# A change to a kernel

A Trainium2 kernel in Tile for eight cores. Each change is traced through the code before it is run; then its result is given, and at the end why.

## The reference

~~~python
import numpy as np
import jax
import jax.numpy as jnp
def _softmax(x, axis=-1):
    return jax.nn.softmax(x, axis=axis)
def _gelu(x):
    return jax.nn.gelu(x, approximate=True)
def _silu(x):
    return jax.nn.silu(x)
def _sigmoid(x):
    return jax.nn.sigmoid(x)
def _layernorm(x, axis=-1, eps=1e-05):
    m = jnp.mean(x, axis=axis, keepdims=True)
    v = jnp.var(x, axis=axis, keepdims=True)
    return (x - m) / jnp.sqrt(v + eps)
def _scatter_add(tgt, idx, src, axis=0):
    return tgt.at[idx].add(src)
def _segment_sum(src, seg, n):
    return jax.ops.segment_sum(src, seg, n)
kernel_name = 'mk_seq_postln_d1_jaxref_r4_ce4fcf'
def setup_float32(seed: int=0):
    np.random.seed(seed)
    _w = jnp.asarray
    def _L0_attn_setup():
        import jax, jax.numpy as jnp
        import numpy as np
        B, N, D = (2, 512, 256)
        H, FD, HD = (16, 16, 64)
        ENC = 128
        EPS = 1e-12
        RD = 4.0
        RRD = 2.0
        R2 = float(np.sqrt(2.0))
        def taylor_exp(x):
            x2 = (x[..., :, None] * x[..., None, :]).reshape(*x.shape[:-1], FD * FD) / R2
            return jnp.concatenate([jnp.ones_like(x[..., :1]), x / RRD, x2 / RD], axis=-1)
        key = jax.random.key(0)
        ks = jax.random.split(key, 7)
        s = 1.0 / np.sqrt(D)
        x = jax.random.normal(ks[0], (B, N, D), dtype=jnp.float32)
        Wq = jax.random.normal(ks[1], (H * FD, D), dtype=jnp.float32) * s
        Wk = jax.random.normal(ks[2], (H * FD, D), dtype=jnp.float32) * s
        Wv = jax.random.normal(ks[3], (H * HD, D), dtype=jnp.float32) * s
        Wk_enc = jax.random.normal(ks[4], (H * FD, D), dtype=jnp.float32) * s
        Wv_enc = jax.random.normal(ks[5], (H * HD, D), dtype=jnp.float32) * s
        Wout = jax.random.normal(ks[6], (D, H * HD), dtype=jnp.float32) * s
        return {'x': x, 'Wq': Wq, 'Wk': Wk, 'Wv': Wv, 'Wk_enc': Wk_enc, 'Wv_enc': Wv_enc, 'Wout': Wout}
    _L0_attn_in = _L0_attn_setup()
    def _L0_ffn_setup():
        import jax, jax.numpy as jnp
        import numpy as np
        E, H, I = (8, 256, 1024)
        B, S = (4, 512)
        key = jax.random.key(0)
        k0, k1, k2, k3 = jax.random.split(key, 4)
        s = 0.02
        return {'hidden_states': jax.random.normal(k0, (B, S, H), dtype=jnp.float32), 'w1': jax.random.normal(k1, (E, H, I), dtype=jnp.float32) * s, 'b1': jnp.zeros((E, I), dtype=jnp.float32), 'w2': jax.random.normal(k2, (E, I, H), dtype=jnp.float32) * s, 'b2': jnp.zeros((E, H), dtype=jnp.float32), 'wr': jax.random.normal(k3, (H, E), dtype=jnp.float32) * s, 'br': jnp.zeros((E,), dtype=jnp.float32)}
    _L0_ffn_in = _L0_ffn_setup()
    _d = {'L0_attn_x': _L0_attn_in['x'], 'L0_attn_Wq': _L0_attn_in['Wq'], 'L0_attn_Wk': _L0_attn_in['Wk'], 'L0_attn_Wv': _L0_attn_in['Wv'], 'L0_attn_Wk_enc': _L0_attn_in['Wk_enc'], 'L0_attn_Wv_enc': _L0_attn_in['Wv_enc'], 'L0_attn_Wout': _L0_attn_in['Wout'], 'L0_ffn_w1': _L0_ffn_in['w1'], 'L0_ffn_b1': _L0_ffn_in['b1'], 'L0_ffn_w2': _L0_ffn_in['w2'], 'L0_ffn_b2': _L0_ffn_in['b2'], 'L0_ffn_wr': _L0_ffn_in['wr'], 'L0_ffn_br': _L0_ffn_in['br']}
    _x0 = _d['L0_attn_x']
    _d['L0_attn_x'] = jax.random.normal(jax.random.fold_in(jax.random.key(0), 1), (8, 512, 256), dtype=_x0.dtype)
    del _x0
    return _d
def reference_float32(L0_attn_x, L0_attn_Wq, L0_attn_Wk, L0_attn_Wv, L0_attn_Wk_enc, L0_attn_Wv_enc, L0_attn_Wout, L0_ffn_w1, L0_ffn_b1, L0_ffn_w2, L0_ffn_b2, L0_ffn_wr, L0_ffn_br):
    def _L0_attn_ref(x, Wq, Wk, Wv, Wk_enc, Wv_enc, Wout):
        import jax, jax.numpy as jnp
        import numpy as np
        B, N, D = (2, 512, 256)
        H, FD, HD = (16, 16, 64)
        ENC = 128
        EPS = 1e-12
        RD = 4.0
        RRD = 2.0
        R2 = float(np.sqrt(2.0))
        def taylor_exp(x):
            x2 = (x[..., :, None] * x[..., None, :]).reshape(*x.shape[:-1], FD * FD) / R2
            return jnp.concatenate([jnp.ones_like(x[..., :1]), x / RRD, x2 / RD], axis=-1)
        b, n, _ = x.shape
        q = (x @ Wq.T).reshape(b, n, H, FD).transpose(0, 2, 1, 3)
        k = (x @ Wk.T).reshape(b, n, H, FD).transpose(0, 2, 1, 3)
        v = (x @ Wv.T).reshape(b, n, H, HD).transpose(0, 2, 1, 3)
        x_enc = x[:, :ENC]
        k_enc = (x_enc @ Wk_enc.T).reshape(b, ENC, H, FD).transpose(0, 2, 1, 3)
        v_enc = (x_enc @ Wv_enc.T).reshape(b, ENC, H, HD).transpose(0, 2, 1, 3)
        k_enc_f = taylor_exp(k_enc)
        q_f = taylor_exp(q)
        k_f = taylor_exp(k)
        A_qk = jnp.einsum('bhnd,bhmd->bhnm', q_f, k_f)
        A_qk = jnp.tril(A_qk)
        y1 = jnp.einsum('bhnm,bhme->bhne', A_qk, v)
        A_qk2 = jnp.einsum('bhnd,bhmd->bhnm', q_f, k_enc_f)
        y2 = jnp.einsum('bhnm,bhme->bhne', A_qk2, v_enc)
        k_state = k_enc_f.sum(axis=2, keepdims=True) + jnp.cumsum(k_f, axis=2)
        z = 1.0 / ((q_f * k_state).sum(axis=-1) + EPS)
        out = (y1 + y2) * z[..., None]
        out = out.transpose(0, 2, 1, 3).reshape(b, n, H * HD)
        return out @ Wout.T
    def _L0_ffn_ref(hidden_states, w1, b1, w2, b2, wr, br):
        import jax, jax.numpy as jnp
        import numpy as np
        E, H, I = (8, 256, 1024)
        B, S = (4, 512)
        b, s, h = hidden_states.shape
        x = hidden_states.reshape(-1, h)
        logits = x @ wr + br
        probs = jax.nn.softmax(logits, axis=-1)
        top_p, top_i = jax.lax.top_k(probs, 2)
        gate = top_p[:, 0] / (top_p[:, 0] + top_p[:, 1])
        top1 = top_i[:, 0]
        out = jnp.zeros_like(x)
        n_experts = w1.shape[0]
        for e in range(n_experts):
            hmid = jax.nn.gelu(x @ w1[e] + b1[e], approximate=False)
            hout = hmid @ w2[e] + b2[e]
            mask = top1 == e
            out = out + jnp.where(mask[:, None], hout * gate[:, None], 0.0)
        return out.reshape(b, s, h)
    x = L0_attn_x
    x = _layernorm(x + _L0_attn_ref(x, L0_attn_Wq, L0_attn_Wk, L0_attn_Wv, L0_attn_Wk_enc, L0_attn_Wv_enc, L0_attn_Wout), axis=-1)
    x = _layernorm(x + _L0_ffn_ref(x, L0_ffn_w1, L0_ffn_b1, L0_ffn_w2, L0_ffn_b2, L0_ffn_wr, L0_ffn_br), axis=-1)
    return x
_drawn_inputs = setup_float32
def setup_float32(seed=0):
    import zlib
    import numpy as np
    out = dict(_drawn_inputs(seed))
    spreads = {'L0_ffn_b1': (0.0, 0.409), 'L0_ffn_b2': (0.0, 0.1), 'L0_ffn_br': (0.0, 0.1)}
    factors = {}
    for name, (base, spread) in spreads.items():
        noise = np.random.default_rng([zlib.crc32(name.encode()), seed]).standard_normal(out[name].shape)
        drawn = base * np.exp(spread * noise) if base else spread * noise
        out[name] = jnp.asarray(drawn.astype(out[name].dtype))
    for name, factor in factors.items():
        out[name] = (out[name] * factor).astype(out[name].dtype)
    return out
def setup_inputs():
    return {k: jnp.asarray(v).astype(jnp.bfloat16) for k, v in setup_float32(0).items()}
def reference(**inputs):
    out = reference_float32(**{k: v.astype(jnp.float32) for k, v in inputs.items()})
    return jax.tree.map(lambda v: v.astype(jnp.bfloat16), out)
~~~

## The kernel

This version passes the check below.

~~~python
from collections import deque
import concourse.bass as bass
from concourse import mybir
from concourse.masks import make_identity
from concourse.replica_groups import PhysicalAddress, get_dma_mask_from_physical, logical_to_physical_core_id
DT = mybir.dt
AF = mybir.ActivationFunctionType
ALU = mybir.AluOpType
BF = DT.bfloat16
F32 = DT.float32
AX = mybir.AxisListType
P = 128
NT = 4
D = 256
H = 16
HD = 64
E = 8
I = 1024
def input_shard_spec():
    return {"L0_attn_x": (("core_a", "core_b", "hbm"), None, None)}
def kernel(tc, ins, outs):
    nc = tc.nc
    out = outs[0]
    from contextlib import ExitStack
    with ExitStack() as st:
        cp = st.enter_context(tc.tile_pool(name="const", bufs=1))
        wk = st.enter_context(tc.tile_pool(name="work", bufs=2))
        body(tc, nc, ins, out, cp, wk)
def body(tc, nc, ins, out, cp, wk):
    with tc.manual_schedule(engines={mybir.EngineType.PE, mybir.EngineType.Activation, mybir.EngineType.DVE}):
        with tc.tile_pool(name="psum", bufs=1, space=bass.MemoryType.PSUM) as ps:
            ctx = attention(tc, nc, ins, cp, wk, ps)
        with tc.tile_pool(name="psum2", bufs=1, space=bass.MemoryType.PSUM) as ps:
            ffn(tc, nc, out, cp, wk, ps, **ctx)
def attention(tc, nc, ins, cp, wk, ps):
    V, S, G, T = nc.vector, nc.scalar, nc.gpsimd, nc.tensor
    x_d = ins["L0_attn_x"]
    g = lambda n: ins["L0_" + n][:]
    def ct(shape, dt, name):
        return cp.tile(shape, dt, name=name)
    uid = [0]
    def psS(dt=F32, shape=None):
        uid[0] += 1
        return ps.tile(shape or [P, 1024], dt, name=f"S{uid[0]}", tag="S", bufs=2)
    def psY(dt=F32, shape=None):
        uid[0] += 1
        return ps.tile(shape or [P, 512], dt, name=f"Y{uid[0]}", tag="Y", bufs=3)
    def psM(dt=F32, shape=None):
        uid[0] += 1
        return ps.tile(shape or [P, 512], dt, name=f"M{uid[0]}", tag="M", bufs=1)
    warm = ct([P, 512], BF, "warm")
    wsc = ct([P, 8], F32, "wsc")
    def keep_warm(n, w=512):
        p_ = psY()
        for _ in range(n):
            T.matmul(p_[:, 0:w], lhsT=warm[:, 0:P], rhs=warm[:, 0:w], start=True, stop=True, skip_group_check=True)
    V.memset(warm[:], 0.0)
    hm = ct([P, 8], F32, "hm")
    V.memset(hm[:], 1.0)
    G.affine_select(hm[:], hm[:], pattern=[[-16, 8]], compare_op=ALU.is_ge, fill=0.0, base=0, channel_multiplier=1)
    G.affine_select(hm[:], hm[:], pattern=[[16, 8]], compare_op=ALU.is_ge, fill=0.0, base=15, channel_multiplier=-1)
    ident = ct([P, P], BF, "ident")
    make_identity(nc, ident[:])
    ones = ct([P, 512], BF, "ones")
    V.memset(ones[:], 1.0)
    tris = ct([P, P], BF, "tris")
    G.affine_select(tris[:], ones[:, 0:P], pattern=[[1, P]], compare_op=ALU.is_ge, fill=0.0, base=-1, channel_multiplier=-1)
    mhalf = ct([P, 1], F32, "mhalf")
    V.memset(mhalf[:], -0.5)
    iota_h = ct([P, 512], DT.float16, "iota_h")
    G.iota(iota_h[:], pattern=[[1, 512]], base=1, channel_multiplier=0, allow_small_or_imprecise_dtypes=True)
    iota8 = ct([P, E], F32, "iota8")
    S.activation(wsc[:], warm[:, 0:8], AF.Gelu)
    xT = ct([P, 2, 512], BF, "xT")
    wqT = ct([P, 2, D], BF, "wqT")
    wkT = ct([P, 2, D], BF, "wkT")
    wkeT = ct([P, 2, D], BF, "wkeT")
    wvT = ct([P, 2, 1024], BF, "wvT")
    wveT = ct([P, 2, 1024], BF, "wveT")
    WO = ct([P, 8, 272], BF, "WO")
    for d_, s_ in ((xT, x_d[0]), (wqT, g("attn_Wq")), (wkT, g("attn_Wk")), (wkeT, g("attn_Wk_enc")),
                   (wveT, g("attn_Wv_enc")), (wvT, g("attn_Wv")), (WO[:, :, 0:256], g("attn_Wout"))):
        nc.sync.dma_start_transpose(out=d_[:, :, :], in_=s_)
    wo = ct([P, 2, 1024], BF, "wo")
    nc.sync.dma_start(out=wo[:], in_=g("attn_Wout").rearrange("(t p) d -> p t d", p=P))
    w1 = [ct([P, 2, I], BF, f"w1_{e}") for e in range(E)]
    w2 = [ct([P, 8, D], BF, f"w2_{e}") for e in range(E)]
    for e in range(E):
        nc.sync.dma_start(out=w1[e][:], in_=g("ffn_w1")[e].rearrange("(k p) i -> p k i", p=P))
        nc.sync.dma_start(out=w2[e][:], in_=g("ffn_w2")[e].rearrange("(k p) d -> p k d", p=P))
    wr = ct([P, 2, E], BF, "wr")
    nc.scalar.dma_start(out=wr[:], in_=g("ffn_wr").rearrange("(t p) e -> p t e", p=P))
    br_p = ct([P, E], BF, "br_p")
    G.memset(br_p[:], 0.0)
    nc.scalar.dma_start(out=br_p[0:1, :], in_=g("ffn_br").rearrange("(o e) -> o e", o=1))
    b1_p = ct([P, I], BF, "b1_p")
    G.memset(b1_p[:], 0.0)
    nc.scalar.dma_start(out=b1_p[0:E, :], in_=g("ffn_b1"))
    b2_r = ct([P, E, D], BF, "b2_r")
    G.memset(b2_r[:], 0.0)
    nc.scalar.dma_start(out=b2_r[0:1, :, :], in_=g("ffn_b2").rearrange("(o e) d -> o e d", o=1))
    keep_warm(7)
    qf = ct([P, 2, 512], BF, "qf")
    kT = ct([P, 2, 512], BF, "kT")
    keT = ct([P, 2, P], BF, "keT")
    qm = [wk.tile([P, 8, 512], BF, name=f"qm{t}", tag="big") for t in range(2)]
    def proj_qk(w_, t, n_):
        p_ = psY()
        for dk in range(2):
            T.matmul(p_[:, 0:n_], lhsT=w_[:, dk, t * P:(t + 1) * P], rhs=xT[:, dk, 0:n_], start=dk == 0, stop=dk == 1)
        return p_[:, 0:n_]
    def mask_q(t):
        for h in range(8):
            V.tensor_scalar(qm[t][:, h, :], qf[:, t, :], hm[:, h:h + 1], None, ALU.mult)
    qp = [proj_qk(wqT, t, 512) for t in range(2)]
    V.tensor_copy(qf[:, 0, :], qp[0])
    S.copy(qf[:, 1, :], qp[1])
    mask_q(0)
    for t in range(2):
        S.copy(kT[:, t, :], proj_qk(wkT, t, 512))
    for t in range(2):
        S.copy(keT[:, t, :], proj_qk(wkeT, t, P))
    V.tensor_scalar(iota8[:], iota_h[:, 0:E], -1.0, None, ALU.add)
    vt = [ct([P, H, 65], BF, f"v{m}") for m in range(5)]
    for m in range(5):
        G.memset(vt[m][:, :, 64:65], 1.0)
    def v_half(m, hf):
        def f():
            p_ = psY()
            w_, tt = (wveT, 0) if m == 0 else (wvT, m - 1)
            for dk in range(2):
                T.matmul(p_[:], lhsT=xT[:, dk, tt * P:(tt + 1) * P], rhs=w_[:, dk, hf * 512:(hf + 1) * 512],
                         start=dk == 0, stop=dk == 1)
            S.copy(vt[m][:, 8 * hf:8 * hf + 8, 0:64], p_[:].rearrange("p (h e) -> p h e", e=64))
        return f
    every = ct([P, 8, NT, D], BF, "every")
    G.memset(every[:], 0.0)
    IW = ct([P, 2, 264], BF, "IW")
    lc = ct([P, 2, E], F32, "lc")
    def wout_prep():
        p_ = psM()
        for k in range(8):
            for dk in range(2):
                T.matmul(p_[:, k * E:(k + 1) * E], lhsT=wo[:, dk, k * P:(k + 1) * P], rhs=wr[:, dk, :], start=dk == 0, stop=dk == 1)
        for dk in range(2):
            T.matmul(p_[:, 64:72], lhsT=ones[:, 0:P], rhs=wr[:, dk, :], start=dk == 0, stop=dk == 1)
        T.matmul(p_[:, 72:80], lhsT=ones[:, 0:P], rhs=br_p[:], start=True, stop=True)
        V.tensor_copy(WO[:, :, 256:264], p_[:, 0:64].rearrange("p (k e) -> p k e", e=E))
        V.tensor_copy(lc[:], p_[:, 64:80].rearrange("p (k e) -> p k e", e=E))
    G.memset(IW[:], 0.0)
    for dk in range(2):
        G.tensor_copy(IW[:, dk, dk * P:(dk + 1) * P], ident[:])
        G.tensor_copy(IW[:, dk, 256:264], wr[:, dk, :])
    b1T = ct([P, 8, E], F32, "b1T")
    def b1_prep():
        p_ = psM()
        for m in range(8):
            T.matmul(p_[:, m * E:(m + 1) * E], lhsT=b1_p[:, m * P:(m + 1) * P], rhs=ident[:, 0:E], start=True, stop=True)
        V.tensor_copy(b1T[:], p_[:, 0:64].rearrange("p (k e) -> p k e", e=E))
    yn = [wk.tile([P, 1024], BF, name=f"yn{j}", tag="yn", bufs=2) for j in range(NT)]
    x1 = ct([P, NT, D], F32, "x1")
    x1b = ct([P, NT, D], BF, "x1b")
    oh = ct([P, NT, 2, E], BF, "oh")
    gate = ct([P, NT], F32, "gate")
    dl = ct([P, NT], F32, "dl")
    ORDER = (1, 2, 3, 0)
    fill = deque()
    Atiles, R, N = {}, {}, {}
    NA = 14
    def do_fill(budget):
        while fill and budget > 0:
            c_, f_ = fill.popleft()
            if f_ is not None:
                f_()
            budget -= c_
    def score_unit(j, t, m):
        s_ = psS()
        k_ = keT[:, t, :] if m == 0 else kT[:, t, (m - 1) * P:m * P]
        for q_ in range(2):
            T.matmul(s_[:, q_ * 512:(q_ + 1) * 512], lhsT=k_, rhs=qm[t][:, 4 * q_:4 * q_ + 4, j * P:(j + 1) * P],
                     start=True, stop=True)
        uid[0] += 1
        a_ = wk.tile([P, 8, P], BF, name=f"A{uid[0]}", tag="A", bufs=NA)
        S.activation(a_[:], s_[:].rearrange("p (h n) -> p h n", n=P), AF.Square, bias=1.0, scale=0.25)
        V.tensor_scalar(a_[:], a_[:], 1.0, None, ALU.add)
        if m == j + 1:
            G.affine_select(a_[:], a_[:], pattern=[[0, 8], [1, P]], compare_op=ALU.is_ge, fill=0.0, base=0, channel_multiplier=-1)
        Atiles[(j, t, m)] = a_
    def av_group(j, t, half):
        y_ = psY()
        yv = y_[:, 0:260].rearrange("p (h e) -> p h e", e=65)
        h0 = t * 8 + half * 4
        def head(i_):
            def f():
                for m in range(j + 2):
                    T.matmul(yv[:, i_, :], lhsT=Atiles[(j, t, m)][:, half * 4 + i_, :], rhs=vt[m][:, h0 + i_, :],
                             start=m == 0, stop=m == j + 1, skip_group_check=True)
            return f
        for i_ in range(4):
            fill.append((30 * (j + 2), head(i_)))
        def norm():
            z_ = wk.tile([P, 4], F32, name=f"z{j}_{t}_{half}", tag="z", bufs=4)
            V.tensor_scalar(z_[:], yv[:, :, 64], 2e-12, None, ALU.add)
            V.reciprocal(z_[:], z_[:])
            V.tensor_tensor(yn[j][:, h0 * 64:(h0 + 4) * 64].rearrange("p (h e) -> p h e", e=64), yv[:, :, 0:64],
                            z_[:].unsqueeze(2).broadcast_to([P, 4, 64]), ALU.mult)
        fill.append((0, norm))
    def post(j):
        yT = wk.tile([P, 8, P], BF, name=f"yT{j}", tag="yT", bufs=2)
        def tr():
            t_ = psM(BF, [P, 1024])
            for k in range(8):
                T.transpose(t_[:, k * P:(k + 1) * P], yn[j][:, k * P:(k + 1) * P], ident[:])
            S.copy(yT[:], t_[:].rearrange("p (a b) -> p a b", b=P))
        fill.append((450, tr))
        def proj():
            r_ = psM()
            for dk in range(2):
                T.matmul(r_[:, 0:264], lhsT=xT[:, dk, j * P:(j + 1) * P], rhs=IW[:, dk, :], start=dk == 0, stop=False)
            for k in range(8):
                T.matmul(r_[:, 0:264], lhsT=yT[:, k, :], rhs=WO[:, k, 0:264], start=False, stop=k == 7)
            st_ = wk.tile([P, 6], F32, name=f"st{j}", tag="st", bufs=2)
            mv = wk.tile([P, 2], F32, name=f"mv{j}", tag="mv", bufs=2)
            rs = wk.tile([P, 1], F32, name=f"rs{j}", tag="rs", bufs=2)
            V.bn_stats(st_[:], r_[:, 0:256])
            V.bn_aggr(mv[:], st_[:])
            V.tensor_scalar(rs[:], mv[:, 1:2], 1e-5, None, ALU.add)
            G.tensor_tensor(rs[:], rs[:], mhalf[:], ALU.pow)
            lg = wk.tile([P, E], F32, name=f"lg{j}", tag="lg", bufs=2)
            l2 = wk.tile([P, E], F32, name=f"l2{j}", tag="l2", bufs=2)
            V.tensor_scalar(l2[:], lc[:, 0, :], mv[:, 0:1], None, ALU.mult)
            V.tensor_tensor(lg[:], r_[:, 256:264], l2[:], ALU.subtract)
            R[j] = (r_, mv, rs, lg)
        fill.append((1350, proj))
        def route():
            r_, mv, rs, lg = R[j]
            nm = N[j] = wk.tile([P, 1], F32, name=f"nm{j}", tag="nm", bufs=2)
            mx = wk.tile([P, 8], F32, name=f"mx{j}", tag="mx", bufs=2)
            mi = wk.tile([P, 8], DT.uint32, name=f"mi{j}", tag="mi", bufs=2)
            ef = wk.tile([P, 1], F32, name=f"ef{j}", tag="ef", bufs=2)
            V.scalar_tensor_tensor(lg[:], lg[:], rs[:, 0:1], lc[:, 1, :], ALU.mult, ALU.add)
            V.scalar_tensor_tensor(nm[:], mv[:, 0:1], -1.0, rs[:], ALU.mult, ALU.mult)
            V.max(mx[:], lg[:])
            V.max_index(mi[:], mx[:], lg[:])
            V.tensor_copy(ef[:], mi[:, 0:1])
            V.tensor_scalar(oh[:, j, 0, :], iota8[:], ef[:, 0:1], None, ALU.is_equal)
            V.tensor_scalar(oh[:, j, 1, :], iota8[:], ef[:, 0:1], None, ALU.is_gt)
            S.activation(x1b[:, j, :], r_[:, 0:256], AF.Identity, scale=rs[:, 0:1], bias=nm[:, 0:1])
            V.tensor_tensor(dl[:, j:j + 1], mx[:, 0:1], mx[:, 1:2], ALU.subtract)
        def late():
            r_, mv, rs, lg = R[j]
            V.tensor_scalar(x1[:, j, :], r_[:, 0:256], mv[:, 0:1], rs[:, 0:1], ALU.subtract, ALU.mult)
        def late_act():
            r_, mv, rs, lg = R[j]
            S.activation(x1[:, j, :], r_[:, 0:256], AF.Identity, scale=rs[:, 0:1], bias=N[j][:, 0:1])
        if j != ORDER[-1]:
            fill.append((600, None))
        fill.append((0, route))
        fill.append((0, late if j != ORDER[-1] else late_act))
    for m, hf in ((0, 0), (1, 0), (2, 0), (0, 1), (1, 1), (2, 1)):
        fill.append((530, v_half(m, hf)))
    first = True
    for j in ORDER:
        for t in range(2):
            for m in [*range(1, j + 2), 0]:
                score_unit(j, t, m)
                if first:
                    first = False
                    mask_q(1)
                do_fill(800)
            for half in range(2):
                av_group(j, t, half)
            if j == ORDER[0] and t == 0:
                fill.append((300, wout_prep))
                fill.append((300, b1_prep))
            if j == ORDER[0]:
                for hf in range(2):
                    fill.append((530, v_half(3 + t, hf)))
        post(j)
    do_fill(1e9)
    keep_warm(8)
    rk = psY()
    cn = psY()
    T.matmul(rk[:, 0:32], lhsT=ones[:, 0:P], rhs=warm[:, 0:32], start=True, stop=False, skip_group_check=True)
    for jj in range(NT):
        j = ORDER[jj]
        for k in range(jj + 1, NT):
            T.matmul(rk[:, ORDER[k] * E:(ORDER[k] + 1) * E], lhsT=ones[:, 0:P], rhs=oh[:, j, 0, :], start=False,
                     stop=False, skip_group_check=True)
        T.matmul(cn[:, 0:16], lhsT=ones[:, 0:P], rhs=oh[:, j, :, :], start=jj == 0, stop=jj == NT - 1)
        T.matmul(rk[:, j * E:(j + 1) * E], lhsT=tris[:], rhs=oh[:, j, 0, :], start=False, stop=jj == NT - 1,
                 skip_group_check=True)
    meta = ct([1, 16], DT.int32, "meta")
    cnf = ct([P, 8], F32, "cnf")
    val = ct([P, NT, E], F32, "val")
    V.tensor_scalar(meta[:, 0:8], cn[0:1, 0:8], 1.0, None, ALU.max)
    V.tensor_copy(meta[:, 8:16], cn[0:1, 8:16])
    V.scalar_tensor_tensor(val[:], rk[:, 0:32].rearrange("p (j e) -> p j e", e=E), 1.0, oh[:, :, 0, :], ALU.add, ALU.mult)
    V.tensor_copy(cnf[:], cn[:, 8:16])
    return dict(x1=x1, x1b=x1b, oh=oh, gate=gate, dl=dl, val=val, cnf=cnf, meta=meta, iota_h=iota_h,
                ident=ident, ones=ones, warm=warm, w1=w1, w2=w2, b1T=b1T, b2_r=b2_r, mhalf=mhalf, every=every, NA=NA)
def ffn(tc, nc, out, cp, wk, ps, x1, x1b, oh, gate, dl, val, cnf, meta, iota_h, ident, ones, warm, w1, w2, b1T,
        b2_r, mhalf, every, NA):
    V, S, G, T = nc.vector, nc.scalar, nc.gpsimd, nc.tensor
    uid = [0]
    def ct(shape, dt, name):
        return cp.tile(shape, dt, name=name)
    def psU(dt=F32, shape=None):
        uid[0] += 1
        return ps.tile(shape or [P, 512], dt, name=f"U{uid[0]}", tag="U", bufs=4)
    def psX():
        uid[0] += 1
        return ps.tile([P, 2, 512], F32, name=f"X{uid[0]}", tag="X", bufs=1)
    def psD(dt=F32, shape=None):
        uid[0] += 1
        return ps.tile(shape or [P, 512], dt, name=f"D{uid[0]}", tag="D", bufs=2)
    def counts(eng):
        key = str(eng.engine)[-4:].replace(".", "_")
        cs = [eng.alloc_register(f"cs{i_}_{key}") for i_ in range(3)]
        for r_, v_ in zip(cs, (1, 512, 2)):
            eng.reg_mov(r_, v_)
        r = [eng.alloc_register(f"cnt{i_}_{key}") for i_ in range(E)]
        eng.load(r, meta[0:1, 0:E])
        return cs, r
    def shapes(eng, cs, r, base, pair):
        one, w_, two = cs
        d2 = (w_, two) if pair else (one, one)
        sh = [eng.shape_register(base + e) for e in range(E)]
        for h_ in range(2):
            eng.move_shape(sh[4 * h_:4 * h_ + 4], [[(one, r[4 * h_ + e]), d2, (one, one), (one, one)] for e in range(4)])
        return sh
    cs_v, r_v = counts(V)
    sh_v1 = shapes(V, cs_v, r_v, 0, False)
    cs_p, r_p = counts(T)
    sh_pe = shapes(T, cs_p, r_p, 0, False)
    cs_a, r_a = counts(S)
    sh_a = shapes(S, cs_a, r_a, 0, False)
    def at(shape, name):
        return wk.tile(shape, BF, name=name, tag="A", bufs=NA)
    xes, hts, pes = {}, {}, {}
    pt2 = [at([P, 2, 512], f"PT{s}") for s in range(2)]
    PT = [pt2[s // 2][:, s % 2] for s in range(NT)]
    ysT = ct([P, 2, 1024], BF, "ysT")
    yes = [at([P, 2, 512], f"ye{i_}") for i_ in range(2)]
    pm2 = [at([P, 2, 512], f"Pm{j}") for j in range(2)]
    Pm = [pm2[j // 2][:, j % 2] for j in range(NT)]
    for y_ in yes:
        G.memset(y_[:], 0.0)
    sl8 = ct([P, NT, E], F32, "sl8")
    slot = ct([P, NT], F32, "slot")
    gt = ct([P, NT], F32, "gt")
    def pbuild(e):
        pe_ = wk.tile([P, NT, 512], BF, name=f"pe{e}", tag="pe", bufs=2)
        for j in range(NT):
            V.tensor_scalar(pe_[:, j, :].shape_from_register(sh_v1[e]), iota_h[:].shape_from_register(sh_v1[e]),
                            val[:, j, e:e + 1], None, ALU.is_equal)
        pes[e] = pe_
    def disp(e):
        s_ = psX()
        for k in range(2):
            for j in range(NT):
                T.matmul(s_[:, k, :].shape_from_register(sh_pe[e]), lhsT=x1b[:, j, k * P:(k + 1) * P],
                         rhs=pes[e][:, j, :].shape_from_register(sh_pe[e]), start=j == 0, stop=j == NT - 1)
        xe = wk.tile([P, 2, 512], BF, name=f"xe{e}", tag="xe", bufs=2)
        V.tensor_copy(xe[:].shape_from_register(sh_v2[e]), s_[:].shape_from_register(sh_v2[e]))
        xes[e] = xe
    def up(e, ms):
        if e not in hts:
            hts[e] = wk.tile([P, 8, 512], BF, name=f"ht{e}", tag="big", bufs=2)
        for m in ms:
            s_ = psU()
            o_ = s_[:]
            for k in range(2):
                T.matmul(o_.shape_from_register(sh_pe[e]), lhsT=w1[e][:, k, m * P:(m + 1) * P],
                         rhs=xes[e][:, k, :].shape_from_register(sh_pe[e]), start=k == 0, stop=k == 1)
            S.activation(hts[e][:, m, :].shape_from_register(sh_a[e]), o_.shape_from_register(sh_a[e]), AF.Gelu,
                         bias=b1T[:, m, e:e + 1])
    def down(e):
        ye = yes[e % 2]
        for m2 in range(2):
            p_ = psD()
            o_ = p_[:].shape_from_register(sh_pe[e])
            T.matmul(o_, lhsT=b2_r[:, e, m2 * P:(m2 + 1) * P], rhs=ones[:].shape_from_register(sh_pe[e]), start=True, stop=False)
            for k in range(8):
                T.matmul(o_, lhsT=w2[e][:, k, m2 * P:(m2 + 1) * P], rhs=hts[e][:, k, :].shape_from_register(sh_pe[e]),
                         start=False, stop=k == 7)
            V.tensor_copy(ye[:, m2, :].shape_from_register(sh_v1[e]), p_[:].shape_from_register(sh_v1[e]))
        V.tensor_copy(ysT[:, :, bass.ds(o_dve[e], 512)], ye[:])
    def slots():
        V.tensor_tensor(sl8[:], oh[:, :, 0, :], cnf[:].unsqueeze(1).broadcast_to([P, NT, E]), ALU.mult)
        V.tensor_tensor(sl8[:], sl8[:], val[:], ALU.add)
        V.tensor_reduce(slot[:], sl8[:], AX.X, ALU.add)
        for j in range(NT):
            V.tensor_scalar(Pm[j], iota_h[:], slot[:, j:j + 1], None, ALU.is_equal)
        S.activation(gt[:], dl[:], AF.Tanh, scale=0.5)
        V.tensor_scalar(gate[:], gt[:], 0.5, 0.5, ALU.mult, ALU.add)
    def pt_build(s):
        t_ = psD(BF, [P, 1024])
        for j in range(NT):
            T.transpose(t_[:, j * P:(j + 1) * P], Pm[j][:, s * P:(s + 1) * P], ident[:])
        V.tensor_copy(PT[s], t_[:, 0:512])
    pbuild(0)
    sh_v2 = shapes(V, cs_v, r_v, E, True)
    disp(0)
    pbuild(1)
    ro = [V.alloc_register(f"off{i_}") for i_ in range(E)]
    V.load(ro, meta[0:1, E:2 * E])
    o_dve = [V.snap(x_, min_val=0, max_val=512) for x_ in ro]
    for e in range(E):
        up(e, range(0, 4))
        if e + 1 < E:
            disp(e + 1)
        up(e, range(4, 8))
        if e + 2 < E:
            pbuild(e + 2)
        if e == 0:
            slots()
        if 2 <= e < 2 + NT:
            pt_build(e - 2)
        if e:
            down(e - 1)
    down(E - 1)
    ys = at([P, NT, D], "ys")
    for h_ in range(2):
        t_ = psD(BF, [P, 1024])
        for s in range(2):
            for dk in range(2):
                T.transpose(t_[:, s * 256 + dk * P:s * 256 + (dk + 1) * P], ysT[:, dk, (2 * h_ + s) * P:(2 * h_ + s + 1) * P], ident[:])
        (V.tensor_copy if h_ == 0 else S.copy)(ys[:, 2 * h_:2 * h_ + 2, :], t_[:, 0:512].rearrange("p (s d) -> p s d", d=D))
    mine = [at([P, D], f"mine{j}") for j in range(NT)]
    pst = []
    for j in range(NT):
        p_ = psU()
        for s in range(NT):
            T.matmul(p_[:, 0:256], lhsT=PT[s][:, j * P:(j + 1) * P], rhs=ys[:, s, :], start=s == 0, stop=s == NT - 1)
        pst.append(p_)
    x2s, mvs, rss = {}, {}, {}
    def ln_a(j):
        x2 = x2s[j] = wk.tile([P, D], F32, name=f"x2{j}", tag="x2", bufs=2)
        st_ = wk.tile([P, 6], F32, name=f"st2{j}", tag="st", bufs=2)
        mv = mvs[j] = wk.tile([P, 2], F32, name=f"mv2{j}", tag="mv", bufs=2)
        rs = rss[j] = wk.tile([P, 1], F32, name=f"rs2{j}", tag="rs", bufs=2)
        V.scalar_tensor_tensor(x2[:], pst[j][:, 0:256], gate[:, j:j + 1], x1[:, j, :], ALU.mult, ALU.add)
        V.bn_stats(st_[:], x2[:])
        V.bn_aggr(mv[:], st_[:])
        V.tensor_scalar(rs[:], mv[:, 1:2], 1e-5, None, ALU.add)
        G.tensor_tensor(rs[:], rs[:], mhalf[:], ALU.pow)
    def ln_b(j):
        V.tensor_scalar(mine[j][:], x2s[j][:], mvs[j][:, 0:1], rss[j][:, 0:1], ALU.subtract, ALU.mult)
    ln_a(0)
    for j in range(1, NT):
        ln_a(j)
        ln_b(j - 1)
    ln_b(NT - 1)
    gather(tc, nc, out, mine, every)
def gather(tc, nc, out, mine, every):
    def engines(src, dst):
        mask = get_dma_mask_from_physical(src, dst)
        return mask, bin(mask).count("1")
    with tc.collective(replica_groups=[list(range(8))], shared_outs=[every[:]], sems=NT) as cc:
        for arm in tc.SwitchCoreId([mybir.EngineType.Pool]):
            rank = arm.logical % 8
            base = arm.logical - rank
            phys = [logical_to_physical_core_id(base + r, arm.node_id_4) for r in range(8)]
            root = PhysicalAddress.from_phys(phys[0], node_id=arm.node_id_4)
            if not rank:
                cc.wait_entry_barrier(synchronizes=[])
            for j in range(NT):
                if rank:
                    cc.remote_dma(every[:, rank, j, :], mine[j][:], remote_sem=cc.sems[j], pid=root.pnc,
                                  routing_id=root.rid, dma_engine_mask=engines(phys[rank], phys[0])[0])
                else:
                    cc.wait_inc(cc.sems[j], sum(engines(phys[r], phys[0])[1] for r in range(1, 8)),
                                acquire=[every[:, 1:8, j, :]])
    for j in range(NT):
        nc.scalar.dma_start(out=out[0, j * P:(j + 1) * P, :], in_=mine[j][:])
        nc.sync.dma_start(out=out[1:8, j * P:(j + 1) * P, :].rearrange("r p d -> p r d"), in_=every[:, 1:8, j, :])
~~~

## The check

Each version is built for the chip and then run in the instruction-level simulator with its race detector on. The run must end, and the outputs must be finite and agree with the reference within bounds. A version can fail by a data race, a semaphore race, a deadlock, NaN or inf, wrong values, a read of memory that it has not written, or a refusal by the build. The simulator fills memory that was never written with NaN and refuses most reads of bytes that still belong to an earlier tile. Tile gives a tile its slot at its first write; tiles of one tag take their slots in the order in which the code first writes them, while other ready work may be reordered; a deadlock over slots is found when the kernel is built.

## Change 1, to the kernel above

~~~diff
--- before.py
+++ after.py
@@ -196,15 +196,14 @@
                     T.matmul(yv[:, i_, :], lhsT=Atiles[(j, t, m)][:, half * 4 + i_, :], rhs=vt[m][:, h0 + i_, :],
                              start=m == 0, stop=m == j + 1, skip_group_check=True)
             return f
-        for i_ in range(4):
-            fill.append((30 * (j + 2), head(i_)))
+        items = [(33 * (j + 2), head(i_)) for i_ in range(4)]
         def norm():
             z_ = wk.tile([P, 4], F32, name=f"z{j}_{t}_{half}", tag="z", bufs=4)
             V.tensor_scalar(z_[:], yv[:, :, 64], 2e-12, None, ALU.add)
             V.reciprocal(z_[:], z_[:])
             V.tensor_tensor(yn[j][:, h0 * 64:(h0 + 4) * 64].rearrange("p (h e) -> p h e", e=64), yv[:, :, 0:64],
                             z_[:].unsqueeze(2).broadcast_to([P, 4, 64]), ALU.mult)
-        fill.append((0, norm))
+        return items + [(0, norm)]
     def post(j):
         yT = wk.tile([P, 8, P], BF, name=f"yT{j}", tag="yT", bufs=2)
         def tr():
@@ -212,7 +211,6 @@
             for k in range(8):
                 T.transpose(t_[:, k * P:(k + 1) * P], yn[j][:, k * P:(k + 1) * P], ident[:])
             S.copy(yT[:], t_[:].rearrange("p (a b) -> p a b", b=P))
-        fill.append((450, tr))
         def proj():
             r_ = psM()
             for dk in range(2):
@@ -231,7 +229,6 @@
             V.tensor_scalar(l2[:], lc[:, 0, :], mv[:, 0:1], None, ALU.mult)
             V.tensor_tensor(lg[:], r_[:, 256:264], l2[:], ALU.subtract)
             R[j] = (r_, mv, rs, lg)
-        fill.append((1350, proj))
         def route():
             r_, mv, rs, lg = R[j]
             nm = N[j] = wk.tile([P, 1], F32, name=f"nm{j}", tag="nm", bufs=2)
@@ -253,30 +250,45 @@
         def late_act():
             r_, mv, rs, lg = R[j]
             S.activation(x1[:, j, :], r_[:, 0:256], AF.Identity, scale=rs[:, 0:1], bias=N[j][:, 0:1])
-        if j != ORDER[-1]:
-            fill.append((600, None))
-        fill.append((0, route))
-        fill.append((0, late if j != ORDER[-1] else late_act))
+        return [(530, tr)], [(1350, proj)], [(0, route), (0, late if j != ORDER[-1] else late_act)]
     for m, hf in ((0, 0), (1, 0), (2, 0), (0, 1), (1, 1), (2, 1)):
         fill.append((530, v_half(m, hf)))
-    first = True
+    n_unit = 0
+    ready, done, later = [], [], deque()
     for j in ORDER:
         for t in range(2):
-            for m in [*range(1, j + 2), 0]:
+            for m in [j + 1, *range(1, j + 1), 0]:
                 score_unit(j, t, m)
-                if first:
-                    first = False
+                if n_unit == 0:
                     mask_q(1)
-                do_fill(800)
-            for half in range(2):
-                av_group(j, t, half)
-            if j == ORDER[0] and t == 0:
+                n_unit += 1
+                if n_unit > 3:
+                    do_fill(850)
+                for group in ready:
+                    fill.extend(group)
+                    if later:
+                        fill.extend(later.popleft())
+                if ready:
+                    later.extend(done)
+                    done = []
+                ready = []
+            ready = [av_group(j, t, half) for half in range(2)]
+            if (j, t) == (ORDER[0], 0):
                 fill.append((300, wout_prep))
                 fill.append((300, b1_prep))
             if j == ORDER[0]:
                 for hf in range(2):
                     fill.append((530, v_half(3 + t, hf)))
-        post(j)
+        if j != ORDER[-1]:
+            done = post(j)
+    for group in ready:
+        fill.extend(group)
+        if later:
+            fill.extend(later.popleft())
+    for stage in later:
+        fill.extend(stage)
+    for stage in post(ORDER[-1]):
+        fill.extend(stage)
     do_fill(1e9)
     keep_warm(8)
     rk = psY()
~~~

### Trace

**Step 1, the hunks.**
- `av_group`: heads cost `33 * (j + 2)` instead of 30, and they and `norm` are returned, not appended. Touches tags Y, A, z, yn.
- `post`: `tr`, `proj` and route plus late are returned as three stages; the `(600, None)` spacer goes. `tr` costs 530. Touches tags M, yn, yT, st, mv, rs, lg, l2, nm, mx, mi, ef.
- Driver: m order becomes `[j + 1, *range(1, j + 1), 0]`; fills start at unit 4 with budget 850; groups wait in `ready`, post stages in `done` and `later`.
- Tail: flushes `ready`, `later` and `post(0)`.

No semaphore, DMA, shape or operand changes; the gather and ffn are untouched.

**Step 2, the m order.** j=1 gives [2,1,0], j=2 gives [3,1,2,0], j=3 gives [4,1,2,3,0], j=0 gives [1,0]. Each set is 0..j+1 once, so every `Atiles[(j, t, m)]` that `head` looks up exists. The diagonal test `m == j + 1` still selects key block j via `(m - 1) * P`. The accumulation in `head` still runs m = 0 to j+1 with `start=m == 0`, so the sums are unchanged.

**Step 3, first trips.** Units are numbered 1-3 (1,0), 4-6 (1,1), 7-10 (2,0), 11-14 (2,1), 15-19 (3,0), 20-24 (3,1), 25-26 (0,0), 27-28 (0,1). Write Gjta and Gjtb for the two halves. Units 1-3 run no fill. Does `mask_q(1)` still precede a read of `qm[1]`? It runs after unit 1, and t=1 starts at unit 4, so it does. After unit 3 the queue is six `v_half`, `wout_prep`, `b1_prep`, v(3,0), v(3,1).
- Unit 4: v(0,0), v(1,0) run (850-530-530 < 0); then G10a, G10b join. `later` and `done` are empty.
- Unit 5: v(2,0), v(0,1). Unit 6: v(1,1), v(2,1). Then v(4,0), v(4,1) join, and `done` = post(1).
- Unit 7: `wout_prep`, `b1_prep`, v(3,0). G11a and G11b join before `later.extend(done)`, so post(1) goes into `later` behind them.
- Unit 8: v(3,1), four heads of G10a. Unit 9: norm, G10b, v(4,0). Unit 10: v(4,1), four heads of G11a.

**Step 4, are the v tiles written before the heads?** G10 reads `vt[0..2]`, heads 0-7, from v(0,0), v(1,0), v(2,0) at units 4-5. G11 reads heads 8-15, from units 5-6. G20 reads `vt[3]`, written at units 7 and 8; G30 reads `vt[4]`, from units 9-10. All producers come earlier in program order. `WO[:, :, 256:264]` and `lc` are written at unit 7, ahead of `proj` of 1.

**Step 5, middle trips.**
- Unit 11: norm of G11a, then G11b complete; queue empty. Then G20a, tr1, G20b, proj1 join; `later` = [route1].
- Unit 12: G20a 528, norm, tr1 (322-530 < 0). Unit 13: G20b, proj1. Unit 14 finds nothing.
- Unit 15: G21a, route1 with late, G21b join; then `later` = post(2).
- Unit 16: G21a, norm, route1, late1, three heads of G21b. Unit 17: the last head and norm.
- Unit 20: G30a, tr2, G30b, proj2 join. Unit 21: G30a (660), norm, tr2. Unit 22: G30b, proj2.

Does tr1 read `yn[1]` before all four of its norms? G11b's norm is at unit 11, tr1 at unit 12: complete. G21b ends at unit 17, before tr2 at unit 21.

**Step 6, last trips.** Unit 25 adds G31a, route2, G31b; `later` = post(3). Unit 26: G31a, norm, route2, late2, two heads of G31b. Unit 27: the two other heads and norm, then G00a, tr3, G00b, proj3 join, leaving route3 in `later`. Unit 28: G00a, norm, tr3, one head of G00b. The tail adds G01a, route3, G01b, then tr0, proj0, route0. Nothing is lost: `done` is empty at the end, since `post` for j=3 moved to `later` at unit 25 and `post(ORDER[-1])` is called separately. `do_fill(1e9)` drains everything, so `oh`, `x1`, `x1b`, `dl` are written for all four j.

**Step 7, can the A tag with 14 slots jam?** PE, Activation and DVE follow code order, so a slot whose readers are coded later than the waiting write could be a cycle. Delaying the heads makes this the serious question. At unit 7 seven tiles are live. At unit 8 all of 1-8 are live; G10b finishes at unit 9, but its fill follows score 9, so live is 9 there. At score 10, tiles 4-10 are live, 7. At score 11, 8. G11b then frees 4-6. Score 12 has 6 live, score 13 has 7, and G20b there frees 7-10. Score 15 has 5. At score 17 tiles 11-17 count 7. At score 22 tiles 15-22 count 8. At score 27 tiles 20-27 count 8. The maximum is 9 of 14, so no wait on a later reader arises. In ffn, the tag is reused after all heads are issued.

**Step 8, tag M with one slot.** `r_` is held from proj to late. The next M writer is the next j's `tr`. Order: wout, b1, tr1, proj1, route1/late1, tr2, proj2, route2/late2, tr3, proj3, route3/late3, tr0, proj0. The FIFO `later` keeps route before the next tr: route1 is at unit 16, tr2 at 21; route3 is queued after G01a, tr0 after G01b. Each tr's `t_` is consumed by `S.copy` at once. No cycle.

**Step 9, tags Y, yn and small tiles.** `y_` is made by `psY()` at the call but takes its slot at its first head. Groups run one after another, with only tr, route or proj between, so at most one or two of 3 Y slots are held. For yn with `bufs=2`, first writes go 1, 2, 3, 0. yn3 is first written in unit 21's norm, after tr1 at unit 12. yn0 is first written at unit 28, after tr2 at unit 21. Both find a released slot. st, mv, rs, lg, l2 carry only one j from proj to late, and `N[j]` likewise. z lives within `norm`.

**Step 10, hazards in PSUM.** Four heads share one bank, and each `start=True` clears the bank's bits. The Trainium skill's PSUM page says this breaks only a group still open; each head closes before the next begins, and data stay. Other work between a group's heads (score matmuls) writes S banks. `norm` reads after the fourth head, tracked by dependency. S has two slots, each freed by its own Square activation, so unfilled units 1-3 simply wait.

**Step 11, Python objects.** `post` returns a tuple of lists; `later.extend(done)` takes the stages, `fill.extend(...)` takes (cost, function) pairs. `j`, `t`, `half` are parameters, so the delayed closures bind properly.

**Step 12, weighing.** The change reorders issue and leaves values alone. The riskiest access is the write of `a_` under `bufs=NA` with delayed readers, closed by the peak of 9 from `do_fill(850)`; next is M's single slot, closed by `later.popleft()` in FIFO order. No fault was found, and a pass is forecast.

Verdict before the run: it passes the check (chance of passing: 95 in 100).

### Result

The version passed the check.

## Why change 1 passed

A near version produced NaN or inf:

~~~text
concourse.bass_interp.WorkerFailure: Worker process crashed during simulation: 1 (exit code 1), 2 (exit code 1), 3 (exit code 1), 4 (exit code 1), 5 (exit code 1), 6 (exit code 1), 7 (exit code 1), 8 (exit code 1)
Worker 1 raised bass_rust.NonfiniteError: M48_466 has 32768 nan elements, 25%
(The other workers' errors are in this exception's `raised`, and on stderr.)
~~~

From that version to this one:

~~~diff
--- before.py
+++ after.py
@@ -255,5 +255,5 @@
         fill.append((530, v_half(m, hf)))
     n_unit = 0
-    ready, later = [], deque()
+    ready, done, later = [], [], deque()
     for j in ORDER:
         for t in range(2):
@@ -269,4 +269,7 @@
                     if later:
                         fill.extend(later.popleft())
+                if ready:
+                    later.extend(done)
+                    done = []
                 ready = []
             ready = [av_group(j, t, half) for half in range(2)]
@@ -278,5 +281,5 @@
                     fill.append((530, v_half(3 + t, hf)))
         if j != ORDER[-1]:
-            later.extend(post(j))
+            done = post(j)
     for group in ready:
         fill.extend(group)
~~~

The easiest place to break is the distance between the last `norm` of a j and its `tr`, which transposes all eight 128-column blocks of `yn[j]`. In this version `done` holds `post(j)` until the loop over `ready` has queued both last groups, and only then does `later.extend(done)` run. So G11a and G11b join at unit 7, while `tr` of j=1 joins between G20a and G20b at unit 11. It is issued at unit 12, after G11b's `norm` at unit 11.

The near version ran `later.extend(post(j))` at the end of j. At unit 7 its loop would queue G11a, then `later.popleft()` giving `tr`, then G11b. The transposes then read columns 768 to 1023 of `yn[1]` (`h0` = 12, four heads of 64) before anything wrote them.

The message fits: `M48_466 has 32768 nan elements, 25%` is 128 × 256 of the 128 × 1024 tile made by `psM(BF, [P, 1024])`, two blocks of eight. Its number also gives the j: counting `uid` through the near version, the 48th tile is the one that the first `tr`, that of j=1, makes in unit 11's fill.

The deciding rule comes from the code and the check's description: a read sees only writes issued earlier in program order, and the simulator fills memory that was never written with NaN, which here the transposes carried into `M48_466`.

The trace in hindsight. The forecast was right. Step 5 decided it, asking "Does tr1 read `yn[1]` before all four of its norms?" and placing G11b's norm at unit 11 and tr1 at unit 12; step 3 supplies the order of `done` and `later`. The recount agrees on the fill budgets, the A peak of 9 of 14, and the order of M and yn writes. One clause is false and harmless: step 9 says that only tr, route or proj run between the groups, but v(4,0) and v(4,1), which also take Y slots, run between G10b and G11a at units 9 and 10; each is copied out at once, so the Y tag still does not jam. Step 12 ranks the A slots as the riskiest access, although the near version broke at `yn`. The pass settles the doubts about A, M, Y and yn slots for the build and the simulator; a chip was not run.

To carry over. When queued closures are staged behind other groups, check for each consumer that every producer of its whole tile, the second half-group included, is put on the queue before it, by running the first stage change by hand.
